# A change to a kernel

A Trainium2 kernel in raw Bass. Each change is traced through the code before it is run; then its result is given, and at the end why.

## The inputs

From the reference program:

~~~python
kernel_name = 'mk_prb_d1_jaxref_r4_4b6281'
~~~

The reference program's inputs, by name, type and shape:

~~~text
L0_attn_hidden_states: float32 [1, 2048, 512]
L0_attn_in_proj_w: float32 [2048, 512]
L0_attn_conv_w: float32 [1024, 4]
L0_attn_conv_b: float32 [1024]
L0_attn_x_proj_w: float32 [64, 1024]
L0_attn_dt_proj_w: float32 [1024, 32]
L0_attn_dt_proj_b: float32 [1024]
L0_attn_A: float32 [1024, 16]
L0_attn_D: float32 [1024]
L0_attn_out_proj_w: float32 [512, 1024]
L0_ffn_gate_w: float32 [64, 512]
L0_ffn_w_gate: float32 [64, 512, 352]
L0_ffn_w_up: float32 [64, 512, 352]
L0_ffn_w_down: float32 [64, 352, 512]
L0_ffn_sw_gate: float32 [512, 704]
L0_ffn_sw_up: float32 [512, 704]
L0_ffn_sw_down: float32 [704, 512]
~~~

## The kernel

This version passes the check below. Parts that the changes do not touch are left out, as marked.

~~~python
import concourse.bass as bass
from concourse import mybir
from concourse.alu_op_type import AluOpType as ALU
from contextlib import ExitStack
F32 = mybir.dt.float32
U32 = mybir.dt.uint32
F32R = mybir.dt.float32r
ACT = mybir.ActivationFunctionType
AX = mybir.AxisListType
T, H = 2048, 512
DI, NS = 1024, 16
TC = 512
NC = T // TC
E, CAP, I = 64, 64, 352
NP = E // 2
ROW = H + E
# ... lines 17 to 28 stand in the diff
    def __init__(self, sem, slack=100):
        self.sem, self.n, self.todo, self.met, self.clock = sem, 0, [], {}, 0.0
        self.slack = slack
    when = {}
    def wait(self, *marks):
        for sem, value in marks:
            if self.met.get(id(sem), 0) < value:
                self.met[id(sem)] = value
                self.todo.append(lambda e, s=sem, v=value: e.wait_ge(s, v))
    def do(self, name, *args, **kw):
        self.n += 1
        self.todo.append(lambda e: self.call(e, name, args, kw).then_inc(self.sem, 1))
        Line.when[id(self.sem), self.n] = self.clock + LAT
        return (self.sem, self.n)
# ... lines 43 to 78 left out
class Port:
    clock = 0.0
    def __init__(self, sem):
        self.sem, self.n = sem, 0
    def start(self, line, f, kb):
        self.n += 16
        line.todo.append(lambda e: f(e).then_inc(self.sem, 16))
        Port.clock = max(Port.clock, line.clock + 1300) + kb * 1024 / 350
        Line.when[id(self.sem), self.n] = Port.clock + 700
        return (self.sem, self.n)
    def load(self, line, out, in_, kb, **kw):
        return self.start(line, lambda e: e.dma_start(out, in_, **kw), kb)
# ... lines 91 to 93 left out
    def scatter_add(self, line, out, in_, idx, kb):
        return self.start(line, lambda e: e.indirect_dma_start(
            out, bass.IndirectOffsetOnAxis(ap=idx, axis=0), in_, None, compute_op=ALU.add), 2 * kb)
class Slot:
    def __init__(self, ap, port=None):
        self.ap, self.port, self.free, self.busy = ap, port, [], False
    def release(self, *marks):
        self.free, self.busy = list(marks), False
class Plan:
    def __init__(self):
        self.marks, self.tasks, self.later, self.now = {}, [], [], 0.0
    def add(self, due, gen, lead=20000, after=()):
        self.later.append((due, len(self.later) + len(self.tasks), gen, lead, after))
    def begin(self):
        for t in list(self.later):
            due, n, gen, lead, after = t
# ... lines 110 to 122 left out
    def ready(self, marks):
        return max([Line.when[id(s), v] for s, v in marks], default=0.0)
    def choose(self):
        best, kept = {}, set()
        for t in self.tasks:
            line, _, names, wants = t[3][:4]
            if not all(k in self.marks for k in names):
                continue
            at = max(line.clock, self.ready([self.marks[k] for k in names]))
# ... lines 132 to 141 left out
            at = max([at] + [self.ready(s.free) for s in got])
            if line not in best or at < best[line][0] - line.slack:
                best[line] = (at, t, got)
        return min(best.values(), key=lambda b: b[0]) if best else None
    def run(self):
        while self.tasks or self.later:
# ... lines 148 to 154 left out
            at, t, got = b
# ... lines 156 to 160 left out
            line, ns, names, _ = t[3][:4]
            for s in got:
                s.busy = True
                line.wait(*s.free)
            line.wait(*[self.marks[k] for k in names])
# ... lines 166 to 176 stand in the diff
            ("ow_d", out_w), ("sd_d", s_down)))
# ... lines 178 to 188 stand in the diff
        used = [0]
        def room(words):
            used[0] += words
            assert used[0] <= SIZE, used[0]
            return arena[:, used[0] - words:used[0]]
        def sem(name):
            return ctx.enter_context(nc.semaphore(name))
        def port(name):
            return Port(sem(name))
        pe, act, dve, pool = (Line(sem(n), w) for n, w in (
            ("s_pe", WPE), ("s_act", WACT), ("s_dve", WDVE), ("s_pool", WPOOL)))
        sp = Line(sem("s_sp"))
        plan = Plan()
        marks, add = plan.marks, plan.add
        idn = room(128)
# ... lines 204 to 210 stand in the diff
        xt = [room(8 * TC) for _ in range(2)]
        dt, u = room(8 * TC), room(8 * TC)
        acc = [room(4 * TC) for _ in range(2)]
        bh = room((2 * NB + NH) * TC)
        b = [bh[:, i * 2 * TC:(i + 1) * 2 * TC] for i in range(NB)]
        h = [bh[:, (2 * NB + i) * TC:(2 * NB + i + 1) * TC] for i in range(NH)]
        xs = [h[i - 4] if i >= 4 else None for i in range(16)]
        bb = [Slot(room(TC), port(f"p_bb{i}")) for i in range(NBB)]
        w1 = [Slot(ring[:, i * 512:(i + 1) * 512], port(f"p_w1{i}")) for i in range(NW1)]
        w1_1 = [Slot(first[:, i * 512:(i + 1) * 512]) for i in range(NHI)]
        xp = [Slot(room(515)) for _ in range(2)]
        th = [Slot(room(512), port(f"p_th{i}")) for i in range(3)]
        px = [Slot(room(2 * TC)) for _ in range(NPX)]
        f_at = used[0]
        gu = [Slot(room(I), port(f"p_gu{i}")) for i in range(NGU)]
        wd = [Slot(room(2 * H), port(f"p_wd{i}")) for i in range(NWD)]
# ... lines 227 to 233 stand in the diff
        def early(words):
            f[0] += words
# ... lines 236 to 243 stand in the diff
        small, mv, bst = early(64), early(32), early(6 * 16)
        dA = [Slot(banks[i]) for i in range(2)]
        hT = [Slot(banks[2 + i]) for i in range(NHT)]
        work = [Slot(banks[2 + NHT + i]) for i in range(6 - NHT)]
        chain = Slot(None)
        p_chain = port("p_chain")
        def blk4(ap):
            return ap.rearrange("p (k n) -> p k n", k=4)
        def tiles(d, c, o):
            return d[c * TC:(c + 1) * TC, o * 128:(o + 1) * 128].rearrange("(k p) e -> p k e", p=128)
        stores = []
        def stored(name, mark):
            marks[name] = mark
            stores.append(mark)
            return mark
        def slot_time(n):
            return T0 + (n * D0 if n < 32 else 32 * D0 + (n - 32) * D1)
        def const(name, dst, src, kb):
            marks[name] = port(f"c_{name}").load(sp, dst, src, kb)
# ... lines 263 to 281 left out
        def more_x():
            for i in range(4, 16):
                yield sp, 60, [], []
                marks["xs", i] = port(f"p_xs{i}").load(sp, xs[i], x[i * 128:(i + 1) * 128, :], 256)
        def load_x(i):
# ... lines 287 to 301 stand in the diff
        def copy_weights(name, dst, src, kb):
            yield sp, 60, [], []
            stored(("copy", name), port("p_copy" + "_".join(map(str, name))).load(sp, dst, src, kb))
        asked, part1 = [], {}
        pe_begin = (pe.sem, 0)
        def ask(src, name, words=512):
            k = len(asked)
            asked.append((src, name, words))
            marks["ask", k] = pe_begin
            return k
        def ask2(src, name):
            k = ask(src, name)
            add(-1e7 + k, in_parts(k), 1e9)
            return k
        def load_w1():
            for k in range(N_W1):
# ... lines 318 to 324 stand in the diff
            return w1_of(k).ap.bitcast(F32)
        Line.when[id(pe.sem), 0] = 0.0
        def in_parts(k):
            s, = yield act, 520, [("w1", k)], [w1_1]
# ... lines 329 to 331 left out
            marks["part2", k] = pool.do("tensor_tensor", w1_of(k).ap, plain(k), s.ap.bitcast(F32), ALU.subtract)
        def product(bk, k, go=True):
# ... lines 334 to 345 left out
        sv, sr, sq, sn = (small[:, k * 16:(k + 1) * 16] for k in range(4))
        mv2 = mv.rearrange("p (i t) -> p i t", t=2)
        def measure(lo, hi):
            at = slice(lo, hi)
            v, r, q, nm = (a[:, at] for a in (sv, sr, sq, sn))
            for i in range(lo, hi):
                yield dve, 790, [("xs" if lo else "x", i)], []
                m = dve.do("bn_stats", bst[:, i * 6:(i + 1) * 6], xs[i] if lo else xtile[i].ap)
                dve.wait(m)
                m = marks["mean", i] = dve.do("bn_aggr", mv2[:, i, :], bst[:, i * 6:(i + 1) * 6])
            yield dve, 70, [("mean", i) for i in range(lo, hi)], []
            marks["var", lo] = dve.do("tensor_scalar", v, mv2[:, at, 1], EPS, None, ALU.add)
            yield act, 230, [("var", lo)], []
            marks["std", lo] = act.do("activation", q, v, ACT.Sqrt)
            yield dve, 1200, [("std", lo)], []
            m = dve.do("reciprocal", r, q)
            dve.wait(m)
            m = dve.do("tensor_tensor", q, r, r, ALU.mult)
            dve.wait(m)
            m = dve.do("tensor_tensor", q, q, v, ALU.mult)
            dve.wait(m)
            m = dve.do("tensor_scalar", q, q, -0.5, 1.5, ALU.mult, ALU.add)
            dve.wait(m)
            m = dve.do("tensor_tensor", r, r, q, ALU.mult)
            dve.wait(m)
            marks["rstd", lo] = dve.do("stt", nm, mv2[:, at, 0], -1.0, r, ALU.mult, ALU.mult)
# ... lines 372 to 380 stand in the diff
            marks["xT_pe", i] = m
            if g == 0:
                s = None
                x1, x2 = (blk4(xn2[:, q * 4 * TC:(q + 1) * 4 * TC])[:, :, k * 128:(k + 1) * 128]
# ... lines 385 to 400 left out
        def store_norm(i):
            yield sp, 60, [("xn", i), ("xT_pe", i)], []
            m = stored(("tab", i), port(f"p_tab{i}").load(
                sp, tab[i * 128:(i + 1) * 128, 0:H], xtile[i % 4].ap, 256))
            xtile[i % 4].release(marks["xT_pe", i], m)
        def store_first():
            yield sp, 60, [("xT", k) for k in range(4)], []
            m = stored("xn0_st", port("p_xn0").load(sp, xn_d[0], xn2[:, :].bitcast(F32), 2048))
            for k in range(4):
                marks["xn_st", k] = m
# ... lines 411 to 422 left out
        def load_xn2():
            p_xn2 = port("p_xn2")
            for q in range(1, len(SESSIONS)):
                g = SESSIONS[q][0]
                yield sp, 60, users(q - 1) + [("xn_st", g * 4 + k) for k in range(4)] + (
# ... lines 428 to 433 stand in the diff
            yield act, 480, [("route_pe", g)], []
            m = marks["lgT", g] = act.do("activation", lt.ap[0:64, :], bk.ap[0:64, :], ACT.Copy)
            bk.release(m)
            bk, = yield pe, 440, [("lgT", g)], [work]
# ... lines 438 to 448 left out
            dve.wait(m)
# ... lines 450 to 452 left out
            dve.wait(m)
# ... lines 454 to 460 left out
            dve.wait(m)
            m = dve.do("memset", mm[:, :, 6:8], 1.0e30)
            dve.wait(m)
            for k in range(4):
                m = dve.do("match_replace", r4[:, k, :], mm[:, k, :], d4[:, k, :], 1.0)
            dve.wait(m)
# ... lines 467 to 469 left out
            dve.wait(m)
            m = dve.do("reciprocal", rc, sm)
            dve.wait(m)
            m = dve.do("tensor_scalar", rc, rc, 0.5, None, ALU.mult)
            dve.wait(m)
# ... lines 475 to 477 left out
            stored(("scores", g), port(f"p_sc{g}").load(
                sp, tab[g * TC:(g + 1) * TC, H:ROW].rearrange("(k p) e -> p k e", p=128), e4, 128))
            bk, = yield pe, 440, [("mask", g)], [work]
            for k in range(4):
# ... lines 482 to 501 stand in the diff
            m = dve.do("tensor_scalar", kt, kf, -1.0, float(T), ALU.mult, ALU.add)
            dve.wait(m)
            m = dve.do("tensor_tensor", kf, kt, zslot[0:64, :], ALU.add)
            dve.wait(m)
# ... lines 506 to 515 left out
        def conv(c, j):
            kw = ask2(inw_d[j], ("in", j // 2))
# ... lines 518 to 523 left out
            act.wait(m0)
            m2 = act.do("activation", hl, bk.ap[:, 509:512], ACT.Copy)
            yield act, 580, [], []
            act.wait(m1, m2)
            marks["tap3", c, j] = act.do(
                "activation", bk.ap[:, :], bk.ap[:, :], ACT.Identity,
                bias=cbh[:, j:j + 1], scale=cwh[:, j * 4 + 3:j * 4 + 4])
            for k in (2, 1, 0):
                yield dve, 670, [("tap%d" % (k + 1), c, j)], []
                marks["tap%d" % k, c, j] = dve.do(
# ... lines 534 to 539 stand in the diff
            if c == 1:
                room_free = [(w, i) for w in ("xn_st", "tab") for i in range(16)]
            elif c > 1:
                room_free = [("out_pe", c - 2, o) for o in range(4)]
            yield dve, 610, [("conv_th", c, j)] + room_free, []
            m = dve.do("stt", xt[c % 2][:, j * TC:(j + 1) * TC], t.ap, 1.0, bk.ap[:, :],
                       ALU.add, ALU.mult)
            t.release(m)
            bk.release(m)
# ... lines 549 to 571 stand in the diff
                m = pe.do("transpose", bk.ap[:, k * 128:(k + 1) * 128], ssm[:, k * 128:(k + 1) * 128], idn)
# ... lines 573 to 603 stand in the diff
            act.wait(m)
            marks["ln", c, hf] = act.do("activation", uh, uh, ACT.Ln, bias=1.0)
            line, ns = (pool, 2450) if c else (dve, 1300)
# ... lines 607 to 613 stand in the diff
                marks["u", c, j] = line.do("tensor_tensor", u[:, s], dt[:, s], xt[c % 2][:, s], ALU.mult)
        def post(c, hf, k):
            j = hf * 4 + k
            kw = ask2(inw_d[8 + j], ("in", 4))
# ... lines 618 to 632 left out
            m = dve.do("stt", by.ap[:, :], xj, D_sb[:, j:j + 1], by.ap[:, :], ALU.mult, ALU.add)
            marks["sum", c, j] = m
            yield dve, 620, [("sum", c, j), ("gate", c, j), ("u", c, j), ("xproj_pe", c)], []
            m = dve.do("stt", xj, t.ap, 0.5, by.ap[:, :], ALU.mult, ALU.mult)
# ... lines 637 to 681 stand in the diff
            *bks, t = yield pe, 655, [("part2", ks[0])] + in_xn2("up", c), [
                work] * (1 + whole) + [th]
            for q, bk in enumerate(bks):
                m = marks["up_pe%d" % q, c, i] = yield from product(bk, ks[q], q == 0)
            marks["up_pe", c, i] = m
            n = 128 if whole else 64
            g, up = bks[0].ap, bks[-1].ap
# ... lines 689 to 704 left out
        def shared_down(c, o):
            ka, kb = ask(sd_d[o, :, 0:512], ("down",)), ask(sd_d[o, :, 512:768], ("down",), 256)
# ... lines 707 to 715 left out
            w1_of(ka).release(m)
            w1_of(kb).release(m)
            marks["down_pe", c, o] = m
            yield act, 480, [("down_pe", c, o)], []
# ... lines 720 to 729 stand in the diff
            ("scores", g) for g in range(NC)]
        tokens = ["idx", "tab0"] + [("tab", i) for i in range(16)] + [("scores", g) for g in range(NC)]
        inits = ["acc0", "x_add"]
# ... lines 733 to 757 left out
        def expert(p):
# ... lines 759 to 772 left out
            for i in range(2):
                for k in range(4):
                    ks = [p * 16 + i * 8 + k * 2 + q for q in range(2)]
# ... lines 776 to 816 left out
            marks["down", p] = m
            yield act, 480, [("down", p)], []
            m = marks["yo", p] = act.do("activation", y.ap, bk.ap[:, :], ACT.Copy)
            bk.release(m)
# ... lines 821 to 827 stand in the diff
            return n // (2 * NS), n // NS % 2, n % NS
        def place_of(c, hf, s):
            return (c * 2 + hf) * NS + s
        def load_rows():
            for n in range(SLOTS):
                c, _, s = place(n)
# ... lines 834 to 838 left out
        def pair(ap):
            return ap.rearrange("p (k n) -> p k n", k=2)
        def make_b():
            for q in range(2 * SLOTS):
                n, r = q // 2, q % 2
# ... lines 844 to 853 stand in the diff
                    sl.release(m)
        def by_pool():
            i = 0
            for n in range(SLOTS):
# ... lines 858 to 861 left out
                C = [CT[c % 2][:, tb * NS + s:tb * NS + s + 1] for tb in range(4)]
                for r in range(2):
                    due, p = slot_time(n + 1) + r * 3000, None
                    for k in range(2):
                        tb, t = 2 * r + k, hT[i % NHT]
# ... lines 867 to 879 left out
        def exps():
            for q in range(4 * SLOTS):
# ... lines 882 to 885 left out
                marks["exp", q] = act.do("activation", d.ap[:, :], dt[:, j * TC:(j + 1) * TC], ACT.Exp,
                                         scale=A_sb[:, j * NS + s:j * NS + s + 1])
        def scans():
            for q in range(4 * SLOTS):
# ... lines 890 to 896 left out
                m = dve.do("scan", h[q % NH], dA[q % 2].ap[:, :],
                           b[q // 2 % NB][:, k % 2 * TC:(k % 2 + 1) * TC],
                           state[:, j * NS + s:j * NS + s + 1] if c else 0.0, ALU.mult, ALU.add)
                dA[q % 2].release(m)
                marks["scan", q] = m
# ... lines 902 to 916 stand in the diff
            for n in range(SLOTS):
                c, hf, s = place(n)
                for tb in range(4):
                    t, = yield pe, 440, [("scan", 4 * n + 3)], [hT[i % NHT]], slot_time(n + 1) + tb * 1500
# ... lines 921 to 928 left out
        def added(c, hf, tb, mark):
# ... lines 930 to 933 left out
        def sums():
            i = 0
            for n in range(SLOTS):
# ... lines 937 to 940 left out
                for tb in range(4):
                    t = hT[i % NHT]
                    i += 1
                    a = acc[hf][:, tb * TC:(tb + 1) * TC]
# ... lines 945 to 953 stand in the diff
                        m = dve.do("stt", a, t.ap[:, :], C, a, ALU.mult, ALU.add)
                    t.release(m)
                    added(c, hf, tb, m)
        def expert_time(p):
            return E0 + p * DE
# ... lines 959 to 985 stand in the diff
            add(1000 + j, conv(0, j), after=["ident"])
        for c in range(NC):
# ... lines 988 to 998 left out
            add(slot_time(32 * c) - 5000, dtproj(c, 1), after=[
                ("ssm", c), ("scan", 4 * (32 * c - 1) + 3)] if c else [("u", 0, 3)])
            for hf in range(2):
                n = 32 * c + 16 * hf + 16
# ... lines 1003 to 1011 stand in the diff
            add(SH0 + q * SHD, route(g, q == 0, before), after=in_xn2("route", g) + (
                [("key", before)] if q else []))
            t = SH0 + q * SHD
# ... lines 1015 to 1020 left out
        add(E0 - 30000, load_gu(), after=f_done)
        add(E0 - 30000, load_wd(), after=f_done)
        add(E0 - 30000, first_zeros(), after=f_done)
# ... lines 1024 to 1031 stand in the diff
        plan.run()
        sp.wait(*stores)
        with nc.Block() as block:
            @block.sync
            def _(e):
                sp.run(e)
            @block.tensor
            def _(e):
                pe.run(e)
            @block.scalar
            def _(e):
                act.run(e)
            @block.vector
            def _(e):
                dve.run(e)
            @block.gpsimd
            def _(e):
                pool.run(e)
def layout(inputs):
# ... lines 1051 to 1053 left out
    up, gt = g[f + "sw_up"], g[f + "sw_gate"]
    cols = [w[:, i * 128:(i + 1) * 128] for i in range(5) for w in (gt, up)]
    cols.append(np.concatenate([gt[:, 640:], up[:, 640:]], axis=1))
# ... lines 1057 to 1063 stand in the diff
        "x": g[a + "hidden_states"].reshape(T, H),
        "in_w": g[a + "in_proj_w"].reshape(16, 128, 4, 128).transpose(0, 3, 2, 1).reshape(16, 128, 512),
        "conv_w": per_channel(g[a + "conv_w"], 4),
# ... lines 1067 to 1074 left out
        "w_gate": g[f + "w_gate"],
        "w_up": g[f + "w_up"],
        "w_down": g[f + "w_down"],
# ... lines 1078 to 1084 stand in the diff
def kernel(**inputs):
    import concourse.bacc as bacc
    from concourse.bass_utils import run_bass_kernel_spmd
    nc = bacc.Bacc("TRN2", target_bir_lowering=False, num_devices=1)
# ... lines 1089 to 1095 stand in the diff
~~~

## The check

Each version is built for the chip and then run in the instruction-level simulator with its race detector on. The run must end, and the outputs must be finite and agree with the reference within bounds. A version can fail by a data race, a semaphore race, a deadlock, NaN or inf, wrong values, a read of memory that it has not written, or a refusal by the build. The simulator fills memory that was never written with NaN and refuses most reads of bytes that still belong to an earlier tile. The race detector takes semaphore waits and drains, with what follows from them, as order. Queue order serves between TensorE's matmuls and transposes, except in the row-tile case below; on another engine it does not order a compute instruction's write after an earlier compute instruction's read, whatever the distance. It also counts as data races, when nothing orders them, two engines on one PSUM bank and 32-partition quadrant, reads included; two matmuls from different row tiles of one tiling mode into one bank and quadrant; and two Pool instructions in which different Q7 cores both read or both write the same 16 partitions, the cores being counted from each operand's start partition. A wait on an engine's compute instruction covers its earlier compute instructions. Most reads of SBUF or PSUM bytes last written under another tensor's name are refused, padding included.

## Change 1, to the kernel above

~~~diff
--- before.py
+++ after.py
@@ -17,12 +17,12 @@
 EPS = 1e-5
 SLOTS = NC * 2 * NS
 NBB, NW1, NHI = 3, 5, 3
-LAT, XT = 200, 12000
+LAT, XT, CP, N0, CT0, ST0 = 200, 32000, 40000, 60000, 25000, 41000
 WPE, WACT, WDVE, WPOOL = 100, 100, 100, 100
-NGU, NWD, NHT, NB, NH, NPX = 8, 2, 2, 3, 16, 0
+NGU, NWD, NHT, NB, NH, NPX, NYO = 8, 2, 2, 3, 16, 0, 1
 XS = {(c, hf): () for c in range(NC) for hf in range(2)}
-T0, D0, D1 = 65000, 10000, 7250
-SH0, SHD = 70000, 70000
+T0, D0, D1 = 56000, 10000, 7250
+SH0, SHD = 45000, 75000
 E0, DE = 440000, 19000
 CS, SCAN, NORM = 9000, 660, 18000
 class Line:
@@ -166,11 +166,11 @@
             line.clock = max(line.clock, at) + ns
             self.step(t, got)
 def moe_mamba(nc, x, in_w, conv_w, conv_b, x_w, dt_w, dt_b, A, D, out_w,
-              gate_w, w_gate, w_up, w_down, s_up, s_down, ident, down_iota, slot_iota, out):
+              gate_w, w_gate, w_up, w_down, s_up, s_down, ident, fold, down_iota, slot_iota, out):
     tab = nc.dram_tensor("tab", [T + CAP, ROW], F32, kind="Internal").ap()
-    acc_d = nc.dram_tensor("acc_d", [T + CAP, H], F32, kind="Internal").ap()
     bc_d = nc.dram_tensor("bc_d", [NC, 2 * NS, TC], F32, kind="Internal").ap()
     xn_d = nc.dram_tensor("xn_d", [NC, 128, 8 * TC], F32, kind="Internal").ap()
+    dtw2_d = nc.dram_tensor("dtw2_d", [2, 96, 512], F32, kind="Internal").ap()
     inw_d, sup_d, gtw_d, xw_d, dtw_d, ow_d, sd_d = (
         nc.dram_tensor(name, w.shape, F32, kind="Internal").ap() for name, w in (
             ("inw_d", in_w), ("sup_d", s_up), ("gtw_d", gate_w), ("xw_d", x_w), ("dtw_d", dt_w),
@@ -178,11 +178,12 @@
     Line.when, Port.clock = {}, 0.0
     ctx = ExitStack()
     with ctx:
-        SIZE = 53120 - 8 * TC - (NW1 + NHI) * 512
+        SIZE = 53120 - 9 * TC - (NW1 + NHI) * 512
         arena = ctx.enter_context(nc.sbuf_tensor("arena", [128, SIZE], F32))
         xn2 = ctx.enter_context(nc.sbuf_tensor("xn2", [128, 8 * TC], F32R))
         ring = ctx.enter_context(nc.sbuf_tensor("ring", [128, NW1 * 512], F32R))
         first = ctx.enter_context(nc.sbuf_tensor("first", [128, NHI * 512], F32R))
+        ts = ctx.enter_context(nc.sbuf_tensor("ts", [128, TC], F32R))
         idx = ctx.enter_context(nc.sbuf_tensor("idx", [128, NP], U32))
         idx_odd = ctx.enter_context(nc.sbuf_tensor("idx_odd", [CAP, NP], U32))
         banks = [ctx.enter_context(nc.psum_tensor(f"bank{i}", [128, 512], F32)) for i in range(8)]
@@ -204,7 +205,7 @@
         A_sb, D_sb = room(8 * NS), room(8)
         cw, cb, dtb = room(32), room(8), room(8)
         cwh, cbh = room(32), room(8)
-        ssm = room(TC)
+        ssm, fold_sb = room(TC), room(128)
         CT = [room(4 * NS) for _ in range(2)]
         state = room(8 * NS)
         halo = room(8 * 3)
@@ -227,7 +228,7 @@
         xg = Slot(room(ROW), port("p_xg"))
         xgT = Slot(room(512))
         mact, mactT = Slot(room(384)), Slot(room(384))
-        yo = [Slot(room(H)) for _ in range(2)]
+        yo = [Slot(room(H)) for _ in range(NYO)]
         wc = [Slot(room(1)) for _ in range(2)]
         f_end = used[0]
         f = [f_at]
@@ -236,8 +237,8 @@
             assert f[0] <= f_end
             return arena[:, f[0] - words:f[0]]
         sact = early(6 * TC)
-        key = early(T)
-        k64 = early(128)
+        down, key = early(T // 2), early(T // 2)
+        k64, kall, kboth = early(128), early(64), early(128)
         zslot, siota = early(64), early(64)
         lg_d, lg_e, lg_r = early(4 * 66), early(4 * E), early(4 * 66)
         m8, top8 = early(12), early(32)
@@ -287,15 +288,18 @@
             yield sp, 60, [("xs", 15)], [xtile[i % 4]]
             load_tile(i)
         def constants():
-            yield sp, 60, [("xs", 15)], []
+            yield sp, 60, [], []
             const("dtb", dtb, dt_b, 4)
             const("A", A_sb, A, 64)
+            const("fold", fold_sb, fold, 64)
             const("D", D_sb, D, 4)
-            const("down", key[0:64, :], down_iota.to_broadcast([64, T]), 512)
             const("siota", siota[0:64, :], slot_iota.to_broadcast([64, 64]), 16)
+            yield sp, 60, [("xs", 15)], []
+            const("down", down[0:64, :], down_iota.to_broadcast([64, T // 2]), 256)
             yield sp, 60, ["sact0"], []
             stored("tab0", port("p_zt").load(sp, tab[T:T + CAP, :], sact[0:64, 0:ROW], 144))
-            stored("acc0", port("p_za").load(sp, acc_d[T:T + CAP, :], sact[0:64, 0:H], 128))
+            stored("acc0", port("p_za").load(sp, out[T:T + CAP, :], sact[0:64, 0:H], 128))
+        def half_taps():
             yield dve, 150, ["cw", "cb"], []
             dve.do("tensor_scalar", cwh, cw, 0.5, None, ALU.mult)
             marks["cwh"] = dve.do("tensor_scalar", cbh, cb, 0.5, None, ALU.mult)
@@ -318,7 +322,8 @@
                 yield sp, 0, [("ask", k)], [], 0
                 src, name, words = asked[k]
                 s, = yield sp, 60, [("copy", name)], [w1[k % NW1]], 0
-                marks["w1", k] = s.port.load(sp, s.ap[:, 0:words].bitcast(F32), src, words / 2)
+                n = 96 if name[0] == "dt2" else 128
+                marks["w1", k] = s.port.load(sp, s.ap[0:n, 0:words].bitcast(F32), src, words / 2)
         def w1_of(k):
             return w1[k % NW1]
         def plain(k):
@@ -372,9 +377,14 @@
         def norm(i):
             g, k = i // 4, i % 4
             xi = xtile[k].ap
-            yield act, 570, [("rstd", 4 if g else 0), ("x", i)], []
-            marks["xn", i] = act.do("activation", xi, xi, ACT.Identity,
-                                    bias=sn[:, i:i + 1], scale=sr[:, i:i + 1])
+            if g == 0 and k % 2:
+                yield dve, 400, [("rstd", 0)], []
+                marks["xn", i] = dve.do("tensor_scalar", xi, xi, sr[:, i:i + 1], sn[:, i:i + 1],
+                                        ALU.mult, ALU.add)
+            else:
+                yield act, 700, [("rstd", 4 if g else 0), ("x", i)], []
+                marks["xn", i] = act.do("activation", xi, xi, ACT.Identity,
+                                        bias=sn[:, i:i + 1], scale=sr[:, i:i + 1])
             bk, = yield pe, 440, [("xn", i), "ident"], [work]
             for c in range(4):
                 m = pe.do("transpose", bk.ap[:, c * 128:(c + 1) * 128], xi[:, c * 128:(c + 1) * 128], idn)
@@ -428,6 +438,7 @@
                     ["xn0_st"] if q == 1 else []), []
                 marks["xn2", q] = p_xn2.load(sp, xn2[:, :].bitcast(F32), xn_d[g], 2048)
         def route(g, first, before):
+            half = slice(g // 2 * 64, g // 2 * 64 + 64)
             kw = ask2(gtw_d, ("gate",))
             bk, lt = yield pe, 655, in_xn2("route", g) + [("part2", kw)], [work, th]
             marks["route_pe", g] = yield from product(bk, kw)
@@ -482,20 +493,31 @@
                 m = pe.do("transpose", bk.ap[0:64, k * 128:(k + 1) * 128], r4[:, k, 0:64], idn)
             marks["mask_pe", g] = m
             yield dve, 600, [("mask_pe", g), "down"], []
-            kg = key[0:64, g * TC:(g + 1) * TC]
-            m = dve.do("tensor_tensor", kg, bk.ap[0:64, :], kg, ALU.mult)
+            at = slice(g % 2 * TC, (g % 2 + 1) * TC)
+            m = dve.do("tensor_tensor", key[half, at], bk.ap[0:64, :], down[0:64, at], ALU.mult)
             bk.release(m)
             marks["key", g] = m
         def dispatch():
-            kk = key[0:64, :]
             names = [("key", g) for g in range(NC)] + ["k64"]
             for r in range(CAP // 8):
+                top = kall[:, r * 8:(r + 1) * 8]
+                yield dve, 1130, names, []
+                marks["top", r] = dve.do("max", top, key)
+                yield dve, 1130, [("top", r)], []
+                m = marks["rest", r] = dve.do("match_replace", key, top, key, 0.0)
+                names = [("rest", r)]
+            yield dve, 4000, names, []
+            both = kboth[0:64, :]
+            dve.do("tensor_copy", both[:, 0:64], kall[0:64, :])
+            m = dve.do("tensor_scalar", both[:, 64:128], kall[64:128, :], -0.5 * T, 0.0, ALU.add, ALU.max)
+            for r in range(CAP // 8):
                 top = k64[0:64, r * 8:(r + 1) * 8]
-                yield dve, 2260, names, []
-                marks["top", r] = dve.do("max", top, kk)
-                yield dve, 2260, [("top", r)], []
-                m = marks["rest", r] = dve.do("match_replace", kk, top, kk, 0.0)
-                names = [("rest", r)]
+                dve.wait(m)
+                m = dve.do("max", top, both)
+                dve.wait(m)
+                m = dve.do("match_replace", both, top, both, 0.0)
+            marks["best"] = m
+            names = ["best"]
             kf, kt = k64[0:64, 0:64], k64[0:64, 64:128]
             yield dve, 800, names + ["siota"], []
             dve.do("stt", zslot[0:64, :], kf, 0.0, siota[0:64, :], ALU.is_equal, ALU.mult)
@@ -534,6 +556,11 @@
                     "stt", bk.ap[:, :], xq.ap[:, k:k + 512], cwh[:, j * 4 + k:j * 4 + k + 1],
                     bk.ap[:, :], ALU.mult, ALU.add)
             xq.release(marks["tap0", c, j])
+            if c == 0:
+                yield act, 520, [("tap0", c, j)], []
+                m = marks["xt", c, j] = act.do("activation", xt[0][:, j * TC:(j + 1) * TC], bk.ap[:, :], ACT.Silu, scale=2.0)
+                bk.release(m)
+                return
             t, = yield act, 520, [("tap0", c, j)], [th]
             marks["conv_th", c, j] = act.do("activation", t.ap, bk.ap[:, :], ACT.Tanh)
             room_free = []
@@ -549,23 +576,32 @@
             marks["xt", c, j] = m
         def xproj(c):
             kw = ask(xw_d, ("x",))
-            w = w1_of(kw)
-            bk, = yield pe, 860, [("w1", kw), ("xt", c, 0)], [work]
-            for j in range(8):
+            bk, t = yield pe, 860, [("w1", kw), ("xt", c, 0), ("xt", c, 1)], [work, th]
+            for j in range(0, 8, 2):
                 if j:
-                    yield pe, 860, [("xt", c, j)], []
-                m = pe.do("matmul", bk.ap[0:64, :], plain(kw)[:, j * 64:(j + 1) * 64],
-                          xt[c % 2][:, j * TC:(j + 1) * TC], start=j == 0, stop=j == 7)
-            w.release(m)
+                    yield pe, 860, [("xt", c, j), ("xt", c, j + 1)], []
+                for q in range(2):
+                    m = pe.do("matmul", bk.ap[q * 64:(q + 1) * 64, :], plain(kw)[:, (j + q) * 64:(j + q + 1) * 64],
+                              xt[c % 2][:, (j + q) * TC:(j + q + 1) * TC], start=j == 0, stop=j == 6)
+            w1_of(kw).release(m)
             marks["xproj_pe", c] = m
-            names = ["ssm0"] if c == 0 else [("dt_pe", c - 1, 7), ("bc", c - 1), ("CT_pe", c - 1)]
-            yield act, 480, [("xproj_pe", c)] + names, []
-            m = act.do("activation", ssm[0:64, :], bk.ap[0:64, :], ACT.Copy)
-            bk.release(m)
-            marks["ssm", c] = m
+            yield act, 480, [("xproj_pe", c)], []
+            m = marks["halves", c] = act.do("activation", t.ap, bk.ap[:, :], ACT.Copy)
+            bk.release(m)
+            bk, = yield pe, 860, [("halves", c), "fold"], [work]
+            m = marks["fold_pe", c] = pe.do("matmul", bk.ap[:, :], fold_sb, t.ap, start=True, stop=True)
+            t.release(m)
+            yield act, 480, [("fold_pe", c)] + ([("dt_pe", c - 1, 7)] if c else []), []
+            marks["ts1", c] = act.do("activation", ts[0:96, :], bk.ap[0:96, :], ACT.Copy)
+            yield dve, 610, [("ts1", c)], []
+            marks["ts", c] = dve.do("tensor_tensor", ts[32:64, :], bk.ap[32:64, :], ts[32:64, :].bitcast(F32),
+                                    ALU.subtract)
+            yield act, 480, [("fold_pe", c), "ssm0"] + ([("bc", c - 1), ("CT_pe", c - 1)] if c else []), []
+            m = marks["ssm", c] = act.do("activation", ssm[96:128, :], bk.ap[96:128, :], ACT.Copy)
+            bk.release(marks["ts", c], m)
         def store_bc(c):
             yield sp, 60, [("ssm", c)], []
-            stored(("bc", c), port(f"p_bc{c}").load(sp, bc_d[c], ssm[32:64, :], 64))
+            stored(("bc", c), port(f"p_bc{c}").load(sp, bc_d[c], ssm[96:128, :], 64))
         def turn_C(c):
             bk, = yield pe, 440, [("ssm", c)], [work]
             for k in range(4):
@@ -573,31 +609,57 @@
             marks["CT_pe", c] = m
             yield act, 250, [("CT_pe", c)] + ([] if c < 2 else [
                 ("acc", c - 2, hf, tb) for hf in range(2) for tb in range(4)]), []
-            m = act.do("activation", blk4(CT[c % 2]), blk4(bk.ap[:, :])[:, :, 48:64], ACT.Copy)
+            m = act.do("activation", blk4(CT[c % 2]), blk4(bk.ap[:, :])[:, :, 112:128], ACT.Copy)
             bk.release(m)
             marks["CT", c] = m
+        def dt_parts(hf, k):
+            s, = yield act, 520, [("w1", k)], [w1_1]
+            marks["part1", k] = act.do("activation", s.ap[0:96, :], plain(k)[0:96, :], ACT.Copy)
+            yield pool, 1400, [("part1", k)], []
+            pool.wait((pool.sem, pool.n))
+            m = marks["part2", k] = pool.do("tensor_tensor", s.ap[64:96, :], plain(k)[64:96, :],
+                                            s.ap[64:96, :].bitcast(F32), ALU.subtract)
+            pool.wait(m)
+            w1_of(k).release(m)
+            part1[k] = s
+            yield sp, 60, [("part2", k)], []
+            marks["dt_st", hf] = m = stored(("copy", ("dt2", hf)), port(f"p_dt2{hf}").load(
+                sp, dtw2_d[hf], s.ap[0:96, :].bitcast(F32), 192))
         def dtproj(c, hf):
-            kw = ask(dtw_d[:, hf * 512:(hf + 1) * 512], ("dt",))
-            w = w1_of(kw)
+            if c:
+                kw = ask(dtw2_d[hf], ("dt2", hf))
+                ready, w = ("w1", kw), w1_of(kw)
+            else:
+                kw = ask(dtw_d[:, hf * 512:(hf + 1) * 512], ("dt",))
+                add(-1e7 + kw, dt_parts(hf, kw), 1e9)
+                ready = ("part2", kw)
             past = []
             if c:
                 n = place_of(c - 1, hf, NS - 1)
                 past = [("b", 2 * n), ("b", 2 * n + 1), ("exp", 4 * n + 3)]
             for k in range(4):
                 j = hf * 4 + k
-                bk, = yield pe, 860, [("w1", kw), ("ssm", c)], [work]
-                m = pe.do("matmul", bk.ap[:, :], plain(kw)[:, k * 128:(k + 1) * 128], ssm,
+                bk, = yield pe, 220, [ready, ("ts", c)], [work]
+                if not c:
+                    w = part1[kw]
+                m = pe.do("matmul", bk.ap[:, :], w.ap[0:96, k * 128:(k + 1) * 128], ts[0:96, :],
                           start=True, stop=True)
                 marks["dt_pe", c, j] = m
                 if k == 3:
-                    w.release(m)
-                yield act, 1150, [("dt_pe", c, j), "dtb"] + past, []
-                act.do("activation", u[:, j * TC:(j + 1) * TC], bk.ap[:, :], ACT.Abs,
-                       bias=dtb[:, j:j + 1])
-                m = act.do("activation", dt[:, j * TC:(j + 1) * TC], bk.ap[:, :], ACT.Relu,
-                           bias=dtb[:, j:j + 1])
-                bk.release(m)
-                marks["v", c, j] = m
+                    w.release(*([m] if c else [m, marks["dt_st", hf]]))
+                s, early_on = slice(j * TC, (j + 1) * TC), c == hf == 0
+                yield act, 580 if early_on else 1150, [("dt_pe", c, j), "dtb"] + past, []
+                m = act.do("activation", u[:, s], bk.ap[:, :], ACT.Abs, bias=dtb[:, j:j + 1])
+                if early_on:
+                    marks["v", c, j] = m
+                    yield dve, 650, [("v", c, j)], []
+                    n = marks["relu", c, j] = dve.do("tensor_scalar", dt[:, s], bk.ap[:, :], dtb[:, j:j + 1], 0.0,
+                                                     ALU.add, ALU.max)
+                    bk.release(m, n)
+                else:
+                    m = act.do("activation", dt[:, s], bk.ap[:, :], ACT.Relu, bias=dtb[:, j:j + 1])
+                    bk.release(m)
+                    marks["v", c, j] = marks["relu", c, j] = m
             uh = u[:, hf * 4 * TC:(hf + 1) * 4 * TC]
             yield act, 6200, [("v", c, hf * 4 + 3)], []
             m = act.do("activation", uh, uh, ACT.Exp, scale=-1.0)
@@ -607,7 +669,7 @@
             for k in range(4):
                 j = hf * 4 + k
                 s = slice(j * TC, (j + 1) * TC)
-                yield line, ns, [("ln", c, hf), ("xt", c, j)], []
+                yield line, ns, [("ln", c, hf), ("relu", c, j), ("xt", c, j)], []
                 m = line.do("tensor_tensor", dt[:, s], dt[:, s], u[:, s], ALU.add)
                 marks["dt", c, j] = m
                 line.wait(m)
@@ -637,45 +699,47 @@
             by.release(m)
             t.release(m)
             marks["y", c, j] = m
-        def outproj(c, o):
-            last = c == NC - 1
-            ka, kb = (ask(ow_d[o, :, i * 512:(i + 1) * 512], ("out",)) for i in range(2))
-            bk, t = yield pe, 218, [("w1", ka), ("w1", kb), ("y", c, 0)], [work, th]
+        def add_out(bk, t, dst, name, names):
+            yield act, 480, [name], []
+            m = marks["sb", name] = act.do("activation", t.ap, bk.ap[:, :], ACT.Copy)
+            bk.release(m)
+            yield pool, 1000, [("sb", name)] + names, [chain]
+            m = stored(("added", name), p_chain.load(
+                pool, dst, t.ap if len(dst.shape) == 2 else blk4(t.ap), 512, accum_op=ALU.add))
+            chain.release(m)
+            t.release(m)
+        def outproj(c, o, js=range(8)):
+            ks = [ask(ow_d[o, :, i * 512:(i + 1) * 512], ("out",)) for i in sorted({j // 4 for j in js})]
+            bk, t = yield pe, 218, [("w1", k) for k in ks] + [("y", c, js[0])], [work, th]
             for tb in range(4):
-                for j in range(8):
-                    if tb or j:
+                for j in js:
+                    if tb or j > js[0]:
                         yield pe, 218, [("y", c, j)], []
                     m = pe.do("matmul", bk.ap[:, tb * 128:(tb + 1) * 128],
                               xt[c % 2][:, j * TC + tb * 128:j * TC + (tb + 1) * 128],
-                              blk4(plain((ka, kb)[j // 4]))[:, j % 4, :], start=j == 0, stop=j == 7)
-            w1_of(ka).release(m)
-            w1_of(kb).release(m)
+                              blk4(plain(ks[(j - js[0]) // 4]))[:, j % 4, :], start=j == js[0], stop=j == js[-1])
+            for k in ks:
+                w1_of(k).release(m)
             marks["out_pe", c, o] = m
-            if last:
-                yield sp, 60, [("moe", p, q) for p in range(NP) for q in range(2)] + [
-                    "x_add"], []
-                sp.wait(*t.free)
-                marks["last", o] = t.port.load(sp, blk4(t.ap), tiles(acc_d, c, o), 256)
-                yield dve, 610, [("out_pe", c, o), ("last", o)], []
-                m = dve.do("tensor_tensor", t.ap, t.ap, bk.ap[:, :], ALU.add)
-                marks["res", o] = m
-                bk.release(m)
-                yield sp, 60, [("res", o)], []
-                m = stored(("out", o), t.port.load(sp, tiles(out, c, o), blk4(t.ap), 256))
-            else:
-                yield act, 480, [("out_pe", c, o)], []
-                m = marks["out_sb", c, o] = act.do("activation", t.ap, bk.ap[:, :], ACT.Copy)
-                bk.release(m)
-                yield pool, 1000, [("out_sb", c, o), ("init", c, o)], [chain]
-                m = stored(("out_add", c, o), p_chain.load(
-                    pool, tiles(acc_d, c, o), blk4(t.ap), 512, accum_op=ALU.add))
-                chain.release(m)
-            t.release(m)
-        def finish():
-            yield sp, 60, [("moe", p, q) for p in range(NP) for q in range(2)] + [
-                ("out_add", c, o) for c in range(NC - 1) for o in range(4)] + ["x_add"], []
-            stored("finish", port("p_fin").load(
-                sp, out[0:(NC - 1) * TC, :], acc_d[0:(NC - 1) * TC, :], 6000))
+            marks["out_pe", c, o, js[0]] = m
+            yield from add_out(bk, t, tiles(out, c, o), ("out_pe", c, o, js[0]), [("init", c, o)])
+        def outproj_last(c):
+            ks = [ask(ow_d[:, :, j * 128:(j + 1) * 128].rearrange("o p e -> p o e"), ("out",)) for j in range(4, 8)]
+            bks = []
+            for j, k in zip(range(4, 8), ks):
+                for tb in range(4):
+                    bks += yield pe, 872, [("y", c, j), ("w1", k)] + [("out_pe", c, i, 0) for i in range(4)] + [
+                        ("turn", SLOTS - 1, 3)], [work + hT + dA] if j == 4 else []
+                    m = pe.do("matmul", bks[tb].ap[:, :], xt[c % 2][:, j * TC + tb * 128:j * TC + (tb + 1) * 128],
+                              plain(k), start=j == 4, stop=j == 7)
+                    marks["last", j, tb] = m
+                w1_of(k).release(m)
+            for tb in range(4):
+                add(-1e6, drain_last(c, tb, bks[tb]), 1e9)
+        def drain_last(c, tb, bk):
+            t, = yield act, 0, [("last", 7, tb)], [th]
+            yield from add_out(bk, t, out[c * TC + tb * 128:c * TC + (tb + 1) * 128, :], ("last", 7, tb), [
+                ("init", c, o) for o in range(4)])
         def shared_up(c, i, before):
             whole = i < 5
             ks = [ask2(sup_d[2 * i + q], ("up", i // 3)) for q in range(1 + whole)]
@@ -720,10 +784,10 @@
             m = marks["down_sb", c, o] = act.do("activation", t.ap, bk.ap[:, :], ACT.Copy)
             bk.release(m)
             yield sp, 60, [("down_sb", c, o)], []
-            t.release(stored(("init", c, o), t.port.load(sp, tiles(acc_d, c, o), blk4(t.ap), 256)))
+            t.release(stored(("init", c, o), t.port.load(sp, tiles(out, c, o), blk4(t.ap), 256)))
         def add_x():
             yield pool, 1000, [("init", c, o) for c in range(NC) for o in range(4)], [chain]
-            m = p_chain.load(pool, acc_d[0:T, :], x[:, :], 8192, accum_op=ALU.add,
+            m = p_chain.load(pool, out[0:T, :], x[:, :], 8192, accum_op=ALU.add,
                             max_dma_last_dim=8192)
             chain.release(stored("x_add", m))
         f_done = ["idx", "tab0", "acc0"] + [("down_pe", c, o) for c in range(NC) for o in range(4)] + [
@@ -821,7 +885,7 @@
             for q in range(2):
                 yield pool, 1000, [("yo", p)] + inits, [chain]
                 ix = idx_odd[:, p:p + 1] if q else idx[0:64, p:p + 1]
-                m = p_chain.scatter_add(pool, acc_d[:, :], y.ap[q * 64:(q + 1) * 64, :], ix, 128)
+                m = p_chain.scatter_add(pool, out[:, :], y.ap[q * 64:(q + 1) * 64, :], ix, 128)
                 chain.release(stored(("moe", p, q), m))
             y.release(m)
         def place(n):
@@ -844,10 +908,11 @@
                 c, hf, s = place(n)
                 j = hf * 4 + 2 * r
                 sl = bb[n % NBB]
-                yield (pool, 2310, [("row", n), ("u", c, j), ("u", c, j + 1)] + (
+                line, ns = (pool, 2310) if n else (dve, 1200)
+                yield (line, ns, [("row", n), ("u", c, j), ("u", c, j + 1)] + (
                     [("scan", 2 * (q - NB) + 1)] if q >= NB else []), [],
                     slot_time(n) - 6000 + r * 2000)
-                m = pool.do("tensor_tensor", pair(b[q % NB]), pair(u[:, j * TC:(j + 2) * TC]),
+                m = line.do("tensor_tensor", pair(b[q % NB]), pair(u[:, j * TC:(j + 2) * TC]),
                             wide(sl.ap), ALU.mult)
                 marks["b", q] = m
                 if r:
@@ -902,15 +967,15 @@
         def keep():
             for n in range(SLOTS - 2 * NS):
                 c, hf, s = place(n)
-                yield dve, 120, [("scan", 4 * n + 3)], [], slot_time(n + 1) - 500
+                yield act, 230, [("scan", 4 * n + 3)], [], slot_time(n + 1) - 500
                 cut = 4 * n % NH == NH - 2
                 for lo in ((0, 2) if cut else (0,)):
                     m = 2 if cut else 4
                     j = hf * 4 + lo
                     hq = (2 * NB + (4 * n + lo) % NH) * TC
-                    m = dve.do("tensor_copy",
+                    m = act.do("activation",
                                state[:, j * NS:(j + m) * NS].rearrange("p (j s) -> p j s", s=NS)[:, :, s],
-                               bh[:, hq:hq + m * TC].rearrange("p (j n) -> p j n", n=TC)[:, :, TC - 1])
+                               bh[:, hq:hq + m * TC].rearrange("p (j n) -> p j n", n=TC)[:, :, TC - 1], ACT.Copy)
                 marks["state", c, hf, s] = marks["kept", n] = m
         def turns():
             i = 0
@@ -945,9 +1010,9 @@
                     C = CT[c % 2][:, tb * NS + s:tb * NS + s + 1]
                     due = slot_time(n + 1) + tb * 1500 + 500
                     if s == 0:
-                        yield dve, 670, [("turn", n, tb), ("CT", c)] + (
+                        yield act, 580, [("turn", n, tb), ("CT", c)] + (
                             [("acc_free", c - 1, hf, k) for k in range(4)] if c else []), [], due
-                        m = dve.do("tensor_scalar", a, t.ap[:, :], C, None, ALU.mult)
+                        m = act.do("activation", a, t.ap[:, :], ACT.Copy, scale=C)
                         marks["first", c, hf, tb] = m
                     else:
                         yield dve, 670, [("turn", n, tb), ("part", hf, tb)], [], due
@@ -959,27 +1024,29 @@
         N_W1 = NC * (8 + 8 + 11 + 1 + 8 + 8 + 1 + 2)
         add(-1e6, load_w1())
         for i in range(4):
-            add(50 + i, copy_weights(("in", i), inw_d[2 * i:2 * i + 2], in_w[2 * i:2 * i + 2], 512))
-        add(54, copy_weights(("x",), xw_d, x_w, 256))
-        add(55, copy_weights(("dt",), dtw_d, dt_w, 512))
-        add(25000, copy_weights(("gate",), gtw_d, gate_w, 256), 0)
-        add(25001, copy_weights(("up", 0), sup_d[0:6], s_up[0:6], 1536), 0)
-        add(40001, copy_weights(("up", 1), sup_d[6:11], s_up[6:11], 1280), 0)
-        add(60000, copy_weights(("down",), sd_d, s_down, 1536), 0)
+            add(50 + i, copy_weights(("in", i), inw_d[2 * i:2 * i + 2], in_w[2 * i:2 * i + 2], 512),
+                after=[("w1", 1)] if i > 1 else [])
+        add(22000, copy_weights(("x",), xw_d, x_w, 256), 0)
+        add(22001, copy_weights(("dt",), dtw_d, dt_w, 512), 0)
+        add(CP, copy_weights(("gate",), gtw_d, gate_w, 256), 0)
+        add(CP + 1, copy_weights(("up", 0), sup_d[0:6], s_up[0:6], 1536), 0)
+        add(CP + 15000, copy_weights(("up", 1), sup_d[6:11], s_up[6:11], 1280), 0)
+        add(CP + 30000, copy_weights(("down",), sd_d, s_down, 1536), 0)
         add(T0 + 60000, copy_weights(("in", 4), inw_d[8:16], in_w[8:16], 2048), 0)
         add(T0 + 120000, copy_weights(("out",), ow_d, out_w, 2048), 0)
         add(XT, more_x(), 0)
-        add(200, constants())
+        add(CT0, constants(), 0)
+        add(-1e6, half_taps())
         add(-9e5, measure(0, 4))
-        add(3000, measure(4, 16))
+        add(XT, measure(4, 16), 0, after=[("xt", 0, 7)])
         for q, g in enumerate((0, 2, 3, 1)):
             for k in range(4):
-                t = 40000 + (q - 1) * NORM + k * NORM / 4 if q else -8e5 + k
+                t = N0 + (q - 1) * NORM + k * NORM / 4 if q else -8e5 + k
                 if q:
                     add(t - 5000, load_x(g * 4 + k))
                 add(t, norm(g * 4 + k))
-                add(t + 5000, store_norm(g * 4 + k))
-        add(6000, store_first())
+                add(t + 5000 if q else 17000 + k, store_norm(g * 4 + k), 20000 if q else 0)
+        add(ST0, store_first(), 0)
         add(7000, load_xn2())
         add(SH0 + 4 * SHD, add_x())
         for j in range(8):
@@ -1003,9 +1070,15 @@
                 for k in range(4):
                     add(slot_time(n + 1) + k * 4000, post(c, hf, k), after=[
                         ("scan", 4 * (n - 2))] + in_xn2("gate", c))
-            for o in range(4):
-                add(slot_time(32 * c + 35) + o * 8000, outproj(c, o),
-                    after=[("y", c, j) for j in range(8)])
+            if c < NC - 1:
+                for o in range(4):
+                    add(slot_time(32 * c + 35) + o * 8000, outproj(c, o),
+                        after=[("y", c, j) for j in range(8)])
+            else:
+                for o in range(4):
+                    add(slot_time(32 * c + 19) + o * 8000, outproj(c, o, range(4)),
+                        after=[("y", c, j) for j in range(4)])
+                add(slot_time(32 * c + 35), outproj_last(c), after=[("y", c, 4)])
         order = (0, 2, 3, 1)
         for q, g in enumerate(order):
             before = order[q - 1] if q else None
@@ -1024,8 +1097,6 @@
         for p in range(NP):
             add(expert_time(p) - 6000, fetch(p), after=f_done if p == 0 else [("wc", p - 1)])
             add(expert_time(p), expert(p), lead=4000, after=f_done if p == 0 else [("gu_pe", p - 1, 1)])
-        add(0, finish(), after=[("out_add", NC - 2, o) for o in range(4)] + [
-            ("moe", p, q) for p in range(NP) for q in range(2)])
         add(0, load_rows(), after=[("bc", 0)])
         for gen in (make_b(), by_pool(), exps(), scans(), keep(), turns(), sums()):
             add(0, gen, after=[("bc", 0)])
@@ -1057,7 +1128,9 @@
     down = np.zeros((768, H), np.float32)
     down[:704] = g[f + "sw_down"]
     dt_w = np.zeros((128, DI), np.float32)
-    dt_w[:32] = g[a + "dt_proj_w"].T
+    dt_w[:96] = np.tile(g[a + "dt_proj_w"].T, (3, 1))
+    eye = np.eye(32, dtype=np.float32)
+    fold = np.block([[eye, eye, eye, 0 * eye], [0 * eye, 0 * eye, 0 * eye, eye]] * 2)
     def per_channel(w, n):
         return w.reshape(8, 128, n).transpose(1, 0, 2).reshape(128, 8 * n)
     arrays = {
@@ -1078,7 +1151,8 @@
         "s_up": np.stack([c.reshape(4, 128, 128).transpose(1, 0, 2).reshape(128, 512) for c in cols]),
         "s_down": down.reshape(6, 128, 4, 128).transpose(2, 1, 0, 3).reshape(4, 128, 768),
         "ident": np.eye(128, dtype=np.float32),
-        "down_iota": (T - np.arange(T, dtype=np.float32)).reshape(1, T),
+        "fold": fold,
+        "down_iota": (T - np.arange(T // 2, dtype=np.float32)).reshape(1, T // 2),
         "slot_iota": np.arange(64, dtype=np.float32).reshape(1, 64),
     }
     return {k: np.ascontiguousarray(v) for k, v in arrays.items()}
@@ -1089,7 +1163,7 @@
     arrays = layout(inputs)
     aps = {k: nc.dram_tensor(k, v.shape, mybir.dt.from_np(v.dtype), kind="ExternalInput").ap()
            for k, v in arrays.items()}
-    out = nc.dram_tensor("out", [T, H], F32, kind="ExternalOutput").ap()
+    out = nc.dram_tensor("out", [T + CAP, H], F32, kind="ExternalOutput").ap()
     moe_mamba(nc, out=out, **aps)
     r = run_bass_kernel_spmd(nc, [arrays], core_ids=[0])
-    return r.results[0]["out"].reshape(1, T, H)
+    return r.results[0]["out"][:T].reshape(1, T, H)
~~~

### Trace

1. The diff in order.
 - Constants: timing values, plus `NYO` = 1.
 - `acc_d` goes and `out` grows to `[T + CAP, H]`. `dtw2_d`, `ts`, `fold_sb` and `fold` are new. `SIZE` loses 512 words.
 - The early region: `key` becomes 128 partitions × 1024, with new `down`, `kall`, `kboth`.
 - `constants` is reordered and `half_taps` split off. `load_w1` loads 96 rows for "dt2".
 - `norm` puts odd tiles of group 0 on DVE.
 - `route` and `dispatch` use a half-split key. `conv` uses Silu for c = 0.
 - `xproj` uses two column halves, a fold, `ts` and `ssm[96:128]`. `dt_parts` and `dtproj` use K = 96.
 - `outproj`, `add_out`, `outproj_last` and `drain_last` replace the final sums. `finish` goes.
 - `make_b` slot 0 moves to DVE. `keep` and the first `sums` move to ACT. Host layout and output slice change.

2. Space. Small rooms: 128+128+8+32+8+8+32+8+512+128+128+128+24 = 1272 words. Then xt 8192, dt and u 8192, acc 4096, bh 22*512 = 11264, bb 1536, xp 1030, th 1536. The f region is 8*352+2*1024+576+512+768+512+2 = 7234. The sum is 44352; `SIZE` = 53120-4608-4096 = 44416, so the assert holds by 64 words. All tensors: 53120 words plus 64 for the indices, 212736 bytes against about 208 KiB. Early: 3072+2048+128+64+128+128+784+44+192 = 6588 ≤ 7234. Space fits.

3. Fold algebra. Half q accumulates on output partitions 64q..64q+63, `start` at j = 0 and `stop` at j = 6. The Trainium skill's PSUM page makes `first_mm` clearing per bank and written quadrant, so half 1's start leaves half 0's bits alone; the row tile is one. Rows of t are dt/BC/dt/BC. `fold` sends rows 0-31 and 64-95 to outputs 0-31, 32-63 and 64-95, and the others to 96-127. That is the full sum, dt three times and B,C once. The store from `ssm[96:128]` and the C columns 112:128 match.

4. Split product. ACT writes rounded values to ts 0:96. DVE, after `ts1`, writes the residue to 32:64. Weights hold high parts in rows 0:64 and the low part in 64:96. The product is hi*hi + hi*lo + lo*hi. `ts` reuse waits `("dt_pe", c - 1, 7)`. DVE on bank quadrant 1 may run beside the ACT `ssm` copy on quadrant 3, which is a different quadrant. Bank release carries both marks.

5. Does `turn_C` read unwritten `ssm` rows? It transposes all 128 partitions, while only 96:128 are now rewritten. The `ssm0` writer is left out. The old ACT write of rows 0:64 waited for `ssm0`, which fits a memset covering them; the extent cannot be settled from printed lines.

6. Pool cores in `dt_parts`. Operands start at partition 64, so cores 0 and 1 touch partitions that cores 4 and 5 touch in full-height instructions. `pool.wait((pool.sem, pool.n))` before and `pool.wait(m)` after close both sides. The SP store waits `part2`. Slot release waits the last matmul and `dt_st`. For c > 0 the load waits `("copy", ("dt2", hf))`, the name that `stored` sets.

7. Early relu. ACT Abs gives `v`, then DVE reads the same bank after waiting `v`, so the two reads cannot collide. The later add waits `("relu", c, j)`, and the bank is released with (m, n).

8. `make_b`, slot 0 on DVE. q = 0 and 1 write b[0] and b[1]. Pool's q = 3 returns to b[0] after scan 1, q = 4 to b[1] after scan 3; those scans consume the DVE results. When c = 1 overwrites u it waits `("b", 30)` and 31 on Pool, which are behind scans 1 and 3, hence behind DVE's reads of u. No race.

9. `keep` and `sums` on ACT. `keep` waits scan 4n+3, which covers the four scans that read old state. Its consumers use "state" and "kept"; the waits in `scans` are left out. The moved `first` waits its turn, CT and `acc_free`; s = 1 on DVE waits `("part", hf, tb)`.

10. Dispatch. For g = 2, at = 0:512, half 64:128. Upper values come from `down`, T-t' for t' in 0..1023; subtracting 1024 gives T-t for t = 1024+t', and empty entries clamp to 0. The top 64 of each half contain the overall top 64. Each max and match_replace pair is separated by waits. All four key blocks cover 128 × 1024.

11. Silu. The bank holds half the convolution; `scale=2.0` restores it and Silu equals (tanh(x/2)+1)*x/2. For `norm` on DVE, `("rstd", 0)` follows stats of tiles 0..3, so the in-place write is ordered.

12. Ring count. The last chunk asks 4 + 4 = 8 weights, the old 4*2, so `N_W1` still holds. `outproj_last` asks four against five slots, in the order j = 4..7 in which they are freed.

13. `outproj_last` banks. Four yields at j = 4 take one slot each from `work + hT + dA`, with free marks waited on PE. The last turn is already planned through `("turn", SLOTS - 1, 3)`. Four separate banks hold groups j = 4..7, so no group clears another.

14. Its weight load has source `"o p e -> p o e"`, shape [128,4,128], and destination `s.ap[:, 0:words]`, [128,512]. The element order agrees: column o*128+e. Could the builder refuse the unequal ranks? Elsewhere `blk4` matches ranks; the Trainium skill does not say that they must match. This stays open as a build risk.

15. DRAM sums. Every accumulate takes `chain`, waiting the previous completion, and waits its `init` (all four for the row-wise adds; `x_add` and `acc0` for experts). Column blocks for j = 0..3 and row blocks for j = 4..7 add up to the same total. `sp.wait(*stores)` includes each, replacing the wait that left with `finish`. The host takes `[:T]`.

16. `NYO` = 1. The `yo` users are left out; `y.release(m)` frees after both scatters. A single slot costs time only if it is drawn from the list.

17. Forecast. No printed line yields a race, a wrong sum or a cycle. Open risks are the rank mismatch in step 14 and the `ssm0` extent in step 5. The riskiest new access is the partition-64 Pool subtract, closed by its wait before and `pool.wait(m)` after. A pass is the likeliest result.

Verdict before the run: it passes the check (chance of passing: 77 in 100).

### Result

The version passed the check.

## Why change 1 passed

A near version failed with a data race:

~~~text
RaceCondition: Serialization hazard (Pool instruction with Q7 core 4 reading SBUF partitions 64-79 then Pool instruction with Q7 core 0 reading SBUF partitions 64-79): the earlier instruction is Pool instruction #21 and engine Pool is only synchronized with Pool instructions through #19 when the current instruction issues; two Q7 cores both reading, or both writing, the same 16 SBUF partitions at the same time can corrupt data and hang the Pool engine (seen on trn2 hardware). Make the Pool engine wait for the earlier instruction's completion before it issues the current one.
Earlier instruction:
[cut]
~~~

From that version to this one (the hunks that bear on the fault; 4 others are left out):

~~~diff
--- before.py
+++ after.py
@@ -611,15 +613,25 @@
             bk.release(m)
             marks["CT", c] = m
-        def dt_parts(k):
+        def dt_parts(hf, k):
             s, = yield act, 520, [("w1", k)], [w1_1]
-            part1[k] = s
             marks["part1", k] = act.do("activation", s.ap[0:96, :], plain(k)[0:96, :], ACT.Copy)
-            yield pool, 1220, [("part1", k)], []
+            yield pool, 1400, [("part1", k)], []
+            pool.wait((pool.sem, pool.n))
             m = marks["part2", k] = pool.do("tensor_tensor", s.ap[64:96, :], plain(k)[64:96, :],
                                             s.ap[64:96, :].bitcast(F32), ALU.subtract)
+            pool.wait(m)
             w1_of(k).release(m)
+            part1[k] = s
+            yield sp, 60, [("part2", k)], []
+            marks["dt_st", hf] = m = stored(("copy", ("dt2", hf)), port(f"p_dt2{hf}").load(
+                sp, dtw2_d[hf], s.ap[0:96, :].bitcast(F32), 192))
         def dtproj(c, hf):
-            kw = ask(dtw_d[:, hf * 512:(hf + 1) * 512], ("dt",))
-            add(-1e7 + kw, dt_parts(kw), 1e9)
+            if c:
+                kw = ask(dtw2_d[hf], ("dt2", hf))
+                ready, w = ("w1", kw), w1_of(kw)
+            else:
+                kw = ask(dtw_d[:, hf * 512:(hf + 1) * 512], ("dt",))
+                add(-1e7 + kw, dt_parts(hf, kw), 1e9)
+                ready = ("part2", kw)
             past = []
             if c:
~~~

The weakest place is the Pool subtract in `dt_parts`, whose operands `s.ap[64:96, :]` and `plain(k)[64:96, :]` start at partition 64. Cores are counted from the operand's start, so Q7 cores 0 and 1 read partitions that cores 4 and 5 read in a full-height subtract such as the one in `in_parts`. Pool's queue order does not hold the cores back.

The near version yielded on `("part1", k)` only, an ACT mark that need not cover the newest Pool instruction. Its message fits: core 4 reads partitions 64-79 in Pool instruction #21, core 0 then reads them, and Pool is synchronized only through #19. The message as cut does not name the operands; #21 is likely a full-height Pool instruction and the later one the `dt_parts` subtract.

Here `pool.wait((pool.sem, pool.n))` makes Pool wait for everything it has issued, and `pool.wait(m)` keeps the next full-height instruction behind the subtract. The rule comes from the message and the stated check; the Trainium skill's GPSIMD page supports it by saying that consecutive Pool instructions are no barrier between cores. The other differing lines that are printed, the stored `dtw2_d` halves with their reload for c > 0 and the later `part1[k] = s`, are not what the message reports.

On a chip. No chip run of this version is shown, and a pass in the simulator leaves that open.

The trace in hindsight. Step 6 decided it: it counted cores from partition 64 and closed both sides with the two Pool waits. The recounts hold: 44352 words used against `SIZE` 44416, 212736 bytes against about 208 KiB, 6588 early words against 7234, and eight asks in the last chunk's output projection. Step 5 (extent of the `ssm0` writer), step 9 (waits in `scans`) and step 16 (`yo` users) rested on left-out lines. The pass settles step 14: the build took the `"o p e -> p o e"` load. It also shows no race reported for step 9 and no deadlock for step 16.

To carry over. When a Pool compute instruction whose operands start at a nonzero partition is placed among full-height ones, count the Q7 cores from each operand's start and look for a wait on Pool's own latest instruction before it and on its completion after it.
